# A change to a kernel

A Trainium2 kernel in raw Bass. Each change is traced through the code before it is run; then its result is given, and at the end why.

## The inputs

From the reference program:

~~~python
kernel_name = 'mk_conv_seq_d4_conv_nhwc256_r2_38a86e'
~~~

The reference program's inputs, by name, type and shape:

~~~text
x: float32 [64, 32, 32, 128]
L0_conv_w1: float32 [256, 256]
L0_conv_b1: float32 [256]
L0_conv_w2: float32 [256]
L0_conv_b2: float32 []
L0_conv_w_y: float32 [128]
L1_conv_Wq: float32 [128, 16]
L1_conv_bq: float32 [16]
L1_conv_Wk: float32 [128, 16]
L1_conv_bk: float32 [16]
L1_conv_Wv: float32 [128, 128]
L1_conv_bv: float32 [128]
L1_conv_gamma: float32 []
L2_conv_wq: float32 [128, 16]
L2_conv_bq: float32 [16]
L2_conv_wk: float32 [128, 16]
L2_conv_bk: float32 [16]
L2_conv_wv: float32 [128, 128]
L2_conv_bv: float32 [128]
L3_conv_w1: float32 [256, 256]
L3_conv_b1: float32 [256]
L3_conv_w2: float32 [256]
L3_conv_b2: float32 []
L3_conv_w_y: float32 [128]
~~~

## The kernel

This version passes the check below. Parts that the changes do not touch are left out, as marked.

~~~python
import math
from contextlib import ExitStack
import numpy as np
import concourse.bass as bass
from concourse import mybir
F32 = mybir.dt.float32
F32R = mybir.dt.float32r
ALU = mybir.AluOpType
ACT = mybir.ActivationFunctionType
AX_X = mybir.AxisListType.X
P = 128
SIDE = 32
CELLS = SIDE * SIDE
BATCH = 64
HID = 256
DQK = 16
BANK = 512
def spiral_path():
    cy = cx = SIDE // 2
    path, seen = [], set()
    def visit(ring, y, x):
        if 0 <= y < SIDE and 0 <= x < SIDE and (y, x) not in seen:
            seen.add((y, x))
            path.append((ring, y, x))
# ... lines 25 to 36 left out
LATE, OLD, NEW, STEP, EDGE = range(5)
def neighbours(y, x):
    near = ((y - 1, x), (y + 1, x), (y, x - 1), (y, x + 1))
    return [(a, b) for a, b in near if 0 <= a < SIDE and 0 <= b < SIDE]
# ... lines 41 to 51 left out
RANK, LEVEL, ENDING_CELLS, ORDER = levels_of_cells()
LEVELS = max(LEVEL.values()) + 1
STARTS = [sum(LEVEL[c] < lv and c not in ENDING_CELLS for c in ORDER) for lv in range(LEVELS + 1)]
OWN_LEVEL = [LEVEL[c] for c in ORDER]
CHUNK = 96
TAIL = 114
WINDOW = 452
def chunk_levels():
    first = [0, 2, 6, 8]
    for lv in range(8, TAIL):
        if STARTS[lv + 1] - STARTS[first[-1]] > CHUNK and lv > first[-1]:
            first.append(lv)
    return first + [TAIL]
CHUNKS = chunk_levels()
ENDING = len(CHUNKS) - 1
def chunk_cells(k):
    return slice(STARTS[TAIL], CELLS) if k == ENDING else slice(STARTS[CHUNKS[k]], STARTS[CHUNKS[k + 1]])
def chunk_size(k):
    return chunk_cells(k).stop - chunk_cells(k).start
def chunk_places():
    places, cursor = {ENDING: 0, 0: chunk_size(ENDING)}, 0
    kept = chunk_size(ENDING) + chunk_size(0)
    for k in range(1, ENDING):
        if cursor + chunk_size(k) > WINDOW:
            cursor = 0
        places[k] = kept + cursor
        cursor += chunk_size(k)
    return places, kept + WINDOW
PLACES, ARENA = chunk_places()
PLACE = [PLACES[k] + n for k in range(ENDING + 1) for n in range(chunk_size(k))]
def chunk_places_of(k):
    return slice(PLACES[k], PLACES[k] + chunk_size(k))
def earlier_tenants(k):
    mine = range(PLACES[k], PLACES[k] + chunk_size(k))
    return [e for e in range(1, k) if k < ENDING and set(mine) & set(range(PLACES[e], PLACES[e] + chunk_size(e)))]
def wavefront():
    at = {c: PLACE[n] for n, c in enumerate(ORDER)}
    position = {c: n for n, c in enumerate(ORDER)}
    members = [[c for c in ORDER if LEVEL[c] == lv] for lv in range(LEVELS)]
# ... lines 91 to 93 left out
    for lv, cells in enumerate(members):
        ops = {kind: [] for kind in (LATE, OLD, NEW, STEP, EDGE)}
        by_turn = {}
        def run(kind, key, n, a, b):
            if ops[kind] and ops[kind][-1][0] == key:
                _, n0, k, a0, b0 = ops[kind][-1]
# ... lines 100 to 125 left out
        for (kind, turn), terms in sorted(by_turn.items()):
            for n, a, b in terms:
                run(kind, turn, n, a, b)
        for kind, out in ((LATE, sums_late), (OLD, sums_old), (NEW, sums_new)):
# ... lines 130 to 134 left out
GRID, ENDS, SUMS_LATE, SUMS_OLD, SUMS_NEW, STEPS, EDGES, FIRST_READ, LAST_READ = wavefront()
def level_size(lv):
    return STARTS[lv + 1] - STARTS[lv] + (ENDS[lv] is not None)
def positive(engine, semaphore, value):
    if not isinstance(value, int) or value > 0:
        engine.wait_ge(semaphore, value)
IMAGES = 32
GROUPS = BATCH // IMAGES
HALVES = HID // P
WIDE = max(level_size(lv) for lv in range(LEVELS))
NC = ENDING + 1
LAYERS = 2
JOBS = LAYERS * BATCH
MT = CELLS // P
UNITS = 2 * MT
DEEP = 4
PROBS = 4
ROW_GROUP = P // 2
ROW_GROUPS = [slice(0, ROW_GROUP), slice(ROW_GROUP, P)]
COPIES = 3
LOW_COPY = {"q": 0, "k": 1}
TOP_ROW = 54
LN2 = math.log(2.0)
JOIN = 64
WEIGHED = 36
A, B, BOTH = range(3)
STREAMS = (A, B, BOTH)
SPAN = {A: range(JOIN), B: range(JOIN), BOTH: range(JOIN, LEVELS)}
PICTURES = {A: slice(0, IMAGES), B: slice(IMAGES, BATCH), BOTH: slice(0, BATCH)}
def count(c):
    return PICTURES[c].stop - PICTURES[c].start
def wait_loaded(engine, n, g, k, loaded, refilled, last_filled):
    if n == 0 or k not in FIRST_LOADS:
        engine.wait_ge(loaded[g][k], 16 * (n + 1))
    else:
        engine.wait_ge(refilled[g], 32 * (IMAGES - (g == B)))
        if g == B:
            engine.wait_ge(last_filled, 2)
def levels_done(n, c, lv):
    return n * len(SPAN[c]) + lv + 1 - SPAN[c].start
def late_count(n, c, lv):
    per = [len(SUMS_LATE[v]) for v in SPAN[c]]
    return n * sum(per) + sum(per[:lv - SPAN[c].start])
def step_turns(c, lv):
    return len(STEPS[lv]) * (2 if (c, lv) == (BOTH, JOIN) else 1)
def turn_count(n, c, lv):
    per = [len(SUMS_OLD[v]) + len(SUMS_NEW[v]) + len(EDGES[v]) + (step_turns(c, v) if v > WEIGHED else 0)
           for v in SPAN[c]]
    return n * sum(per) + sum(per[:lv - SPAN[c].start])
def streams_at(lv):
    return (A, B) if lv < JOIN else (BOTH,)
def own_parts(lv):
    n = STARTS[lv + 1] - STARTS[lv]
    return [(0, n, PLACE[STARTS[lv]])] * (n > 0) + ([(n, 1, ENDS[lv])] if ENDS[lv] is not None else [])
def columns(t, c, lv, o=0, k=None):
    n, b = level_size(lv), count(c)
    return t[:, 0:b * n].rearrange("p (b n) -> p b n", b=b)[:, :, o:o + (n if k is None else k)]
def cells(t, c, lv):
    return t[:, PICTURES[c], 0:level_size(lv)]
def first_chunks(lv, first_use):
    return [k for k in range(NC) if min(first_use[chunk_cells(k)]) == lv]
FIRST_LOADS = sorted((k for k in range(NC) if not earlier_tenants(k)),
                     key=lambda k: (min(FIRST_READ[chunk_cells(k)]), -chunk_size(k) if k else -CELLS))
KEPT = sum(chunk_size(k) for k in FIRST_LOADS if k != ENDING)
OPEN = STARTS[CHUNKS[ENDING - 1]]
def is_job(i):
    return 0 <= i < JOBS
def job_layer(i):
    return i // IMAGES % LAYERS
def job_image(i):
    return i // (LAYERS * IMAGES) * IMAGES + i % IMAGES
def half(h):
    return slice(h * BANK, (h + 1) * BANK)
def tile(m):
    return slice(m * P, (m + 1) * P)
def queries_at(g, h):
    return h if g == 0 else 1 - h
def network(nc, ctx, t):
    sb = lambda name, shape, dt=F32: ctx.enter_context(nc.sbuf_tensor(name, shape, dt))
    sem = lambda name: ctx.enter_context(nc.semaphore(name))
    psum = [ctx.enter_context(nc.psum_tensor(f"psum{n}", [P, CELLS], F32)) for n in range(4)]
    inner = [nc.dram_tensor(f"layer{n}_out", [BATCH, P, CELLS], F32, kind="Internal").ap() for n in range(3)]
    scan_in = [t["x_cells"], inner[2]]
    scan_out = [inner[0], t["y_cells"]]
    scan_weights = [[t[f"L{n}_conv_{w}"] for w in ("w1", "b1", "w2", "b2", "w_y")] for n in (0, 3)]
    heads = [[t[f"L1_conv_{w}"] for w in ("Wq", "bq", "Wk", "bk", "Wv", "bv")],
             [t[f"L2_conv_{w}"] for w in ("wq", "bq", "wk", "bk", "wv", "bv")]]
    shift_row = [nc.dram_tensor(f"shift_row{n}", [2, CELLS], F32, kind="Internal").ap() for n in range(2)]
    arena = sb("arena", [P, BATCH, ARENA])
    shared = [sb(f"shared{n}", [P, BATCH * WIDE]) for n in range(4)]
    near = [shared[n][:].rearrange("p (b n) -> p b n", b=BATCH) for n in range(2)]
    hidden = [shared[2 + h][:].rearrange("p (b n) -> p b n", b=BATCH) for h in range(HALVES)]
    w1_own = [sb(f"w1_own{n}", [P, HID]) for n in range(2)]
    w1_sum = [sb(f"w1_sum{n}", [P, HID]) for n in range(2)]
    b1_col = [sb(f"b1_col{n}", [P, HALVES]) for n in range(2)]
    w2_col = [sb(f"w2_col{n}", [P, HALVES]) for n in range(2)]
# ... lines 231 to 265 left out
    def pre(c, lv, h):
        return psum[c if c != BOTH else 3 * (1 - lv % 2)][:, half(h)]
    def step(c, lv):
        return psum[2][:, half(c)] if c != BOTH else psum[1][:, half(lv % 2)]
    scan_weights_in = [sem(f"scan_weights_in{n}") for n in range(2)]
    scan_weights_ready = sem("scan_weights_ready")
    refilled, last_filled, x_tail = [sem(f"refilled{g}") for g in range(GROUPS)], sem("last_filled"), sem("x_tail")
    loaded = [[sem(f"loaded{g}_{k}") for k in range(NC)] for g in range(GROUPS)]
    stored = [[sem(f"stored{g}_{k}") for k in range(NC)] for g in range(GROUPS)]
# ... lines 275 to 277 left out
    weights_turn = sem("weights_turn")
# ... lines 279 to 293 left out
    keys_ready, probs_ready, mixed, out_ready = (sem(n) for n in ("keys_ready", "probs_ready", "mixed", "out_ready"))
    block = ctx.enter_context(nc.Block())
    HEADS_CLEARED = 4 * LAYERS + 2
    HEADS_IN = 16 * ((3 + 3 + 6 + 6 + 2) * LAYERS + 1)
    HEADS_READY = 18
    LOG_TURNS = 11
    @block.sync
    def _(sp):
        def wait_level(g, n, lv):
            c = g if lv < JOIN else BOTH
            sp.wait_ge(updated[c], levels_done(n, c, lv))
        def load(n, g, k):
            for e in earlier_tenants(k):
                sp.wait_ge(stored[g][e], 16 * (n + 1))
                wait_level(g, n, max(LAST_READ[chunk_cells(e)]))
            sp.dma_start(arena[:, PICTURES[g], chunk_places_of(k)],
                         scan_in[n][PICTURES[g], :, chunk_cells(k)].rearrange("b c n -> c b n")
                         ).then_inc(loaded[g][k], 16)
        def store(n, g, k):
            wait_level(g, n, max(OWN_LEVEL[chunk_cells(k)]))
            sp.dma_start(scan_out[n][PICTURES[g], :, chunk_cells(k)].rearrange("b c n -> c b n"),
                         arena[:, PICTURES[g], chunk_places_of(k)]).then_inc(stored[g][k], 16)
        def load_heads():
            sp.wait_ge(heads_cleared, HEADS_CLEARED)
            for n, (wq, bq, wk, bk, wv, bv) in enumerate(heads):
                for g in range(COPIES):
                    rows = slice(DQK * g, DQK * (g + 1))
                    sp.dma_start(wk_rows[n][:, rows], wk).then_inc(heads_in, 16)
                    sp.dma_start(wq_rows[n][:, rows], wq).then_inc(heads_in, 16)
                    for first in (0, ROW_GROUP):
                        rows = slice(first + DQK * g, first + DQK * (g + 1))
                        sp.dma_start(bq_rows[n][rows, :], bq.rearrange("(d a) -> d a", a=1)).then_inc(heads_in, 16)
                        sp.dma_start(bk_rows[n][rows, :], bk.rearrange("(d a) -> d a", a=1)).then_inc(heads_in, 16)
                sp.dma_start(wv_sb[n][:], wv).then_inc(heads_in, 16)
                sp.dma_start(bv_col[n][:], bv.rearrange("(c a) -> c a", a=1)).then_inc(heads_in, 16)
            sp.dma_start(gamma_col[:], t["L1_conv_gamma"].to_broadcast([P, 1])).then_inc(heads_in, 16)
        def load_first_images():
            for k in range(ENDING - 1):
                sp.wait_ge(stored[A][k], 16)
            sp.wait_ge(scan_weights_ready, 2 * (2 + HALVES))
            for i in range(DEEP):
                sp.dma_start(x[i][:, 0:OPEN], inner[0][i, :, 0:OPEN]).then_inc(x_in[i], 16)
        def refill(i):
            if is_job(i) and job_layer(i) == LAYERS - 1 and i < JOBS - 1:
                g, b = i // (LAYERS * IMAGES), job_image(i)
                sp.wait_ge(out_stored[i % DEEP], 16 * (i // DEEP + 1))
                first = PLACES[0]
                sp.dma_start(arena[:, b, first:first + KEPT], inner[LAYERS][b, :, 0:KEPT]).then_inc(refilled[g], 16)
                sp.dma_start(arena[:, b, chunk_places_of(ENDING)], inner[LAYERS][b, :, chunk_cells(ENDING)]
                             ).then_inc(refilled[g], 16)
        def load_image(i):
            if not is_job(i) or i < DEEP:
                return
            if i >= DEEP:
                sp.wait_ge(out_stored[i % DEEP], 16 * (i // DEEP))
            if job_layer(i) > 0:
                e = i - IMAGES
                sp.wait_ge(out_stored[e % DEEP], 16 * (e // DEEP + 1))
            elif i == DEEP:
                for k in (ENDING - 1, ENDING):
                    sp.wait_ge(stored[A][k], 16)
            elif i == LAYERS * IMAGES:
                for k in range(NC):
                    sp.wait_ge(stored[B][k], 16)
            sp.dma_start(x[i % DEEP][:], inner[job_layer(i)][job_image(i), :, :]).then_inc(x_in[i % DEEP], 16)
        def store_image(i):
            if is_job(i):
                sp.wait_ge(out_ready, 2 * i + 2)
                sp.dma_start(inner[job_layer(i) + 1][job_image(i), :, :], x[i % DEEP][:]
                             ).then_inc(out_stored[i % DEEP], 16)
        def swap_queries(i):
            if is_job(i):
                sp.wait_ge(q_ready, i + 1)
                for g in range(2):
                    sp.dma_start(q[i % 3][ROW_GROUPS[g], half(1)].bitcast(F32),
                                 q[i % 3][ROW_GROUPS[1 - g], half(0)].bitcast(F32)).then_inc(q_swapped[i % 2], 16)
        def store_shift(i):
            if is_job(i):
                sp.wait_ge(shift_turned, i + 1)
                positive(sp, shift_placed[i % 2], 48 * (i // 2))
                sp.dma_start(shift_row[i % 2].rearrange("a (m p) -> (a m) p", p=P), turned[i % 2][:]
                             ).then_inc(shift_stored[i % 2], 16)
# ... lines 376 to 392 left out
        with nc.allow_non_contiguous_dma(reason="small weight columns"):
# ... lines 394 to 415 left out
            for g in range(GROUPS):
                for k in range(NC):
                    sp.wait_ge(stored[g][k], 16 * 2)
    @block.gpsimd
    def _(pool):
        for n in range(LAYERS):
            nc.gpsimd.memset(wq_rows[n][:], 0.0).then_inc(heads_cleared, 1)
            nc.gpsimd.memset(wk_rows[n][:], 0.0).then_inc(heads_cleared, 1)
            nc.gpsimd.memset(bq_rows[n][:], 0.0).then_inc(heads_cleared, 1)
            nc.gpsimd.memset(bk_rows[n][:], 0.0).then_inc(heads_cleared, 1)
        nc.gpsimd.memset(ident[:], 0.0).then_inc(heads_cleared, 1)
        pool.wait_ge(heads_cleared, 4 * LAYERS + 1)
        nc.gpsimd.affine_select(out=ident[:], in_=ident[:], compare_op=ALU.not_equal, fill=1.0,
                                base=0, pattern=[[-1, P]], channel_multiplier=1).then_inc(heads_cleared, 1)
        def late_sums(n, c, lv):
            for g in (A, B) if c == BOTH else (c,):
                for k in first_chunks(lv, FIRST_READ):
                    wait_loaded(pool, n, g, k, loaded, refilled, last_filled)
            if lv >= 2:
                for e in STREAMS if c == BOTH else (c,):
                    if lv - 2 in SPAN[e]:
                        pool.wait_ge(pre_ready[e], levels_done(n, e, lv - 2) * HALVES)
            turn = late_count(n, c, lv)
            for o, w, s0, s1 in SUMS_LATE[lv]:
                out = near[lv % 2][:, PICTURES[c], o:o + w]
                if s0 is None:
                    pool.wait_ge(late_ready[c], turn)
                in0 = out if s0 is None else arena[:, PICTURES[c], s0:s0 + w]
                nc.gpsimd.tensor_tensor(out, in0, arena[:, PICTURES[c], s1:s1 + w], ALU.add
                                        ).then_inc(late_ready[c], 1)
                turn += 1
        def split_probs(i, u):
            if is_job(i):
                n = UNITS // 2 * i + u // 2
                pool.wait_ge(probs_rounded, n + 1)
                nc.gpsimd.tensor_tensor(probs_low[n % 2][:], probs[u % PROBS], probs_high[n % 2][:], ALU.subtract
                                        ).then_inc(probs_split, 1)
        def log_sums(i):
# ... lines 454 to 456 left out
            pool.wait_ge(shrink_ready, i + 1)
            nc.gpsimd.tensor_tensor(ratio[:], shrink[i % 2][:], total[i % 2][:], ALU.mult).then_inc(log_turn, 1)
            pool.wait_ge(log_turn, turn + 1)
            nc.gpsimd.tensor_scalar(excess[:], ratio[:], -1.0, None, ALU.add).then_inc(log_turn, 1)
            nc.gpsimd.tensor_tensor(log_sum[:], top[i % 2][:], guess[i % 2][:], ALU.subtract).then_inc(log_turn, 1)
            pool.wait_ge(log_turn, turn + 3)
            nc.gpsimd.tensor_tensor(square[:], excess[:], excess[:], ALU.mult).then_inc(log_turn, 1)
            nc.gpsimd.tensor_scalar(slope[:], excess[:], -0.25, 1.0 / 3.0, ALU.mult, ALU.add).then_inc(log_turn, 1)
            pool.wait_ge(log_turn, turn + 5)
            nc.gpsimd.tensor_tensor(slope[:], slope[:], excess[:], ALU.mult).then_inc(log_turn, 1)
        def shift_values(i):
            if not is_job(i):
# ... lines 469 to 471 left out
            pool.wait_ge(log_turn, turn)
            nc.gpsimd.tensor_scalar(slope[:], slope[:], -0.5, None, ALU.add).then_inc(log_turn, 1)
            nc.gpsimd.tensor_tensor(log_sum[:], log_sum[:], excess[:], ALU.subtract).then_inc(log_turn, 1)
            pool.wait_ge(log_turn, turn + 2)
            nc.gpsimd.tensor_tensor(slope[:], slope[:], square[:], ALU.mult).then_inc(log_turn, 1)
            pool.wait_ge(log_turn, turn + 3)
            nc.gpsimd.tensor_tensor(ratio[:], log_sum[:], slope[:], ALU.subtract).then_inc(log_turn, 1)
            pool.wait_ge(log_turn, turn + 4)
            positive(pool, shift_rows, i - 1)
            nc.gpsimd.tensor_copy(high, ratio[:]).then_inc(log_turn, 1)
            pool.wait_ge(log_turn, turn + 5)
            nc.gpsimd.tensor_tensor(low, ratio[:], high, ALU.subtract).then_inc(shift_ready, 1)
        def scan(n):
            for lv in range(LEVELS):
                for c in streams_at(lv):
                    late_sums(n, c, lv)
# ... lines 488 to 498 left out
    def _(dve):
        def larger_first(n):
            turn = n * 36
            rows = x[DEEP - 1][:, n * HID:(n + 1) * HID]
            part = [x[DEEP - 2][:, tile(m)] for m in range(6)]
            negated = x[DEEP - 2][:, 0:HID]
            nc.vector.tensor_scalar(negated, rows, -1.0, None, ALU.mult).then_inc(weights_turn, 1)
            nc.vector.tensor_scalar(signs[:], w2_col[n][:], -1.0, None, ALU.mult).then_inc(weights_turn, 1)
            dve.wait_ge(weights_turn, turn + 2)
            nc.vector.tensor_tensor(rows, rows, negated, ALU.max).then_inc(weights_turn, 1)
            nc.vector.tensor_tensor(signs[:], signs[:], w2_col[n][:], ALU.max).then_inc(weights_turn, 1)
            turn += 2
            dve.wait_ge(weights_turn, turn + 2)
            nc.vector.tensor_tensor(part[0], rows[:, tile(1)], rows[:, tile(0)], ALU.is_gt).then_inc(weights_turn, 1)
            nc.vector.tensor_tensor(choice[:, 0:1], signs[:, 1:2], signs[:, 0:1], ALU.is_gt).then_inc(weights_turn, 1)
            dve.wait_ge(weights_turn, turn + 4)
            nc.vector.tensor_scalar(part[1], part[0], -1.0, 1.0, ALU.mult, ALU.add).then_inc(weights_turn, 1)
            nc.vector.tensor_scalar(choice[:, 1:2], choice[:, 0:1], -1.0, 1.0, ALU.mult, ALU.add
                                    ).then_inc(weights_turn, 1)
            turn += 6
            for w in (w1_own[n], w1_sum[n]):
                dve.wait_ge(weights_turn, turn)
                first, second = w[:, tile(0)], w[:, tile(1)]
                nc.vector.tensor_tensor(part[2], first, part[1], ALU.mult).then_inc(weights_turn, 1)
                nc.vector.tensor_tensor(part[3], second, part[0], ALU.mult).then_inc(weights_turn, 1)
                nc.vector.tensor_tensor(part[4], first, part[0], ALU.mult).then_inc(weights_turn, 1)
                nc.vector.tensor_tensor(part[5], second, part[1], ALU.mult).then_inc(weights_turn, 1)
                dve.wait_ge(weights_turn, turn + 4)
                nc.vector.tensor_tensor(first, part[2], part[3], ALU.add).then_inc(weights_turn, 1)
                nc.vector.tensor_tensor(second, part[4], part[5], ALU.add).then_inc(weights_turn, 1)
                turn += 6
            for w in (w2_col[n], b1_col[n]):
                dve.wait_ge(weights_turn, turn)
                first, second = w[:, 0:1], w[:, 1:2]
                nc.vector.tensor_tensor(choice[:, 2:3], first, choice[:, 1:2], ALU.mult).then_inc(weights_turn, 1)
                nc.vector.tensor_tensor(choice[:, 3:4], second, choice[:, 0:1], ALU.mult).then_inc(weights_turn, 1)
                nc.vector.tensor_tensor(choice[:, 4:5], first, choice[:, 0:1], ALU.mult).then_inc(weights_turn, 1)
                nc.vector.tensor_tensor(choice[:, 5:6], second, choice[:, 1:2], ALU.mult).then_inc(weights_turn, 1)
                dve.wait_ge(weights_turn, turn + 4)
                nc.vector.tensor_tensor(first, choice[:, 2:3], choice[:, 3:4], ALU.add).then_inc(weights_turn, 1)
                nc.vector.tensor_tensor(second, choice[:, 4:5], choice[:, 5:6], ALU.add).then_inc(weights_turn, 1)
                turn += 6
            dve.wait_ge(weights_turn, turn)
            big, small = w2_col[n][:, 0:1], w2_col[n][:, 1:2]
            nc.vector.tensor_scalar(w2_ratio[n][:], big, 0.0, None, ALU.is_equal).then_inc(weights_turn, 1)
            dve.wait_ge(weights_turn, turn + 1)
            nc.vector.tensor_tensor(w2_ratio[n][:], w2_ratio[n][:], big, ALU.add).then_inc(weights_turn, 1)
            dve.wait_ge(weights_turn, turn + 2)
            nc.vector.reciprocal(w2_ratio[n][:], w2_ratio[n][:]).then_inc(weights_turn, 1)
            dve.wait_ge(weights_turn, turn + 3)
            nc.vector.tensor_tensor(w2_ratio[n][:], w2_ratio[n][:], small, ALU.mult).then_inc(weights_turn, 1)
            dve.wait_ge(weights_turn, turn + 4)
        def prepare_scan(n):
            dve.wait_ge(scan_weights_in[n], 16 * 9)
            larger_first(n)
            nc.vector.tensor_scalar(w1_sum[n][:], w1_sum[n][:], 0.25, None, ALU.mult).then_inc(scan_weights_ready, 1)
            nc.vector.tensor_tensor(b2wy[n][:], b2wy[n][:], wy_col[n][:], ALU.mult).then_inc(scan_weights_ready, 1)
            for h in range(HALVES):
                nc.vector.tensor_scalar(w2wy[n][h][:], w2wy[n][h][:], w2_col[n][:, h:h + 1], None,
                                        ALU.mult).then_inc(scan_weights_ready, 1)
            dve.wait_ge(scan_weights_ready, (n + 1) * (2 + HALVES))
        def prepare_heads():
            dve.wait_ge(heads_in, HEADS_IN)
            nc.vector.tensor_copy(ident_r[:], ident[:]).then_inc(heads_ready, 1)
            nc.vector.tensor_tensor(bv_col[0][:], bv_col[0][:], gamma_col[:], ALU.mult).then_inc(heads_ready, 1)
            nc.vector.tensor_scalar(wv_sb[0][:], wv_sb[0][:], gamma_col[:], None, ALU.mult).then_inc(heads_ready, 1)
            turn = 3
            for a, g in LOW_COPY.items():
                first = slice(DQK * g, DQK * (g + 1))
                second = slice(ROW_GROUP + DQK * g, ROW_GROUP + DQK * (g + 1))
                nc.vector.tensor_reduce(low_rows[a][:], ident[:, first], AX_X, ALU.add).then_inc(heads_ready, 1)
                nc.vector.tensor_reduce(other_rows[:], ident[:, second], AX_X, ALU.add).then_inc(heads_ready, 1)
                turn += 2
# ... lines 572 to 595 left out
        def old_sums(n, c, lv):
# ... lines 597 to 599 left out
                    if lv - 2 in SPAN[e]:
                        dve.wait_ge(updated[e], levels_done(n, e, lv - 2))
            for m, (o, w, s0, s1) in enumerate(SUMS_OLD[lv]):
                out = near[lv % 2][:, PICTURES[c], o:o + w]
                if s0 is None and m > 0:
                    dve.wait_ge(near_turn[c], turn_count(n, c, lv) + m)
                in0 = out if s0 is None else arena[:, PICTURES[c], s0:s0 + w]
                nc.vector.tensor_tensor(out, in0, arena[:, PICTURES[c], s1:s1 + w], ALU.add
                                        ).then_inc(near_turn[c], 1)
        def new_sums(n, c, lv):
            if lv <= WEIGHED:
                dve.wait_ge(updated[c], levels_done(n, c, lv - 1))
            turn = turn_count(n, c, lv)
            done = len(SUMS_OLD[lv])
            for o, w, s0, s1 in SUMS_NEW[lv]:
                out = near[lv % 2][:, PICTURES[c], o:o + w]
                if s0 is None and done > 0:
                    dve.wait_ge(near_turn[c], turn + done)
                in0 = out if s0 is None else arena[:, PICTURES[c], s0:s0 + w]
                in1 = arena[:, PICTURES[c], s1:s1 + w]
                if lv <= WEIGHED:
                    nc.vector.tensor_tensor(out, in0, in1, ALU.add).then_inc(near_turn[c], 1)
                else:
                    nc.vector.scalar_tensor_tensor(out, in1, b2wy[n][:], in0, ALU.add, ALU.add
                                                   ).then_inc(near_turn[c], 1)
                done += 1
            for o, w, near_cells in EDGES[lv]:
                out = near[lv % 2][:, PICTURES[c], o:o + w]
                if done > 0:
                    dve.wait_ge(near_turn[c], turn + done)
                nc.vector.tensor_scalar(out, out, 4.0 / near_cells, None, ALU.mult).then_inc(near_turn[c], 1)
                done += 1
        def sums(n, c, lv):
            old_sums(n, c, lv)
            new_sums(n, c, lv)
        def weigh(n, c, lv):
            dve.wait_ge(tanh_ready[c], levels_done(n, c, lv) * HALVES)
            nc.vector.scalar_tensor_tensor(cells(hidden[0], c, lv), cells(hidden[1], c, lv), w2_ratio[n][:],
                                           cells(hidden[0], c, lv), ALU.mult, ALU.add).then_inc(weighed[c], 1)
# ... lines 639 to 650 left out
                    nc.vector.scalar_tensor_tensor(out, columns(step(e, lv - 1), e, lv - 1, s1, w), factor, out,
                                                   ALU.mult, ALU.add).then_inc(near_turn[c], 1)
                    done += 1
        def update(n, c, lv):
            dve.wait_ge(step_ready[c], levels_done(n, c, lv))
            for o, w, place in own_parts(lv):
                own = arena[:, PICTURES[c], place:place + w]
                ins = nc.vector.scalar_tensor_tensor(own, columns(step(c, lv), c, lv, o, w), b2wy[n][:], own,
                                                     ALU.add, ALU.add)
            ins.then_inc(updated[c], 1)
        def scan(n):
            weigh(n, A, 0)
            for c in (A, B):
                old_sums(n, c, 1)
            for lv in range(WEIGHED):
                for c in (A, B):
                    update(n, c, lv)
                    new_sums(n, c, lv + 1)
                    if c == A:
                        weigh(n, B, lv)
                    elif lv + 1 < WEIGHED:
                        weigh(n, A, lv + 1)
                    if lv + 2 <= WEIGHED:
                        old_sums(n, c, lv + 2)
                    else:
                        sums(n, c, lv + 2)
                if (n, lv) == (0, 20):
                    prepare_scan(1)
            for lv in range(WEIGHED, JOIN - 1):
                for c in (A, B):
                    add_steps(n, c, lv + 1)
                    update(n, c, lv)
                    if lv + 2 < JOIN:
                        sums(n, c, lv + 2)
            sums(n, BOTH, JOIN)
            add_steps(n, BOTH, JOIN)
            for c in (A, B):
                update(n, c, JOIN - 1)
            for lv in range(JOIN, LEVELS):
                if lv + 1 < LEVELS:
                    sums(n, BOTH, lv + 1)
                    add_steps(n, BOTH, lv + 1)
                update(n, BOTH, lv)
# ... lines 694 to 718 left out
        def take_shift(i):
            if is_job(i):
                dve.wait_ge(shift_rows, i + 1)
                positive(dve, shift_stored[i % 2], 16 * (i // 2))
                nc.vector.tensor_copy(turned[i % 2][:], misc_ps[0:2 * MT, 0:P]).then_inc(shift_turned, 1)
# ... lines 724 to 729 left out
        def low_values(i):
            if is_job(i):
                dve.wait_ge(v_rounded, i + 1)
                nc.vector.tensor_tensor(v_low[i % 2][:], misc_ps, v_high[i % 2][:], ALU.subtract
                                        ).then_inc(v_ready, 1)
        def guess_log(i):
            if is_job(i):
                dve.wait_ge(row_summed, MT * (i + 1))
                nc.vector.tensor_scalar(guess[i % 2][:], total[i % 2][:].bitcast(mybir.dt.int32), LN2 / 2.0**23,
                                        -(127.0 - 0.043) * LN2, ALU.mult, ALU.add).then_inc(guess_ready, 1)
        def output(i, h):
            if is_job(i):
                dve.wait_ge(mixed, UNITS * i + MT * (h + 1))
                nc.vector.scalar_tensor_tensor(x[i % DEEP][:, half(h)], mix_ps, bv_col[job_layer(i)][:],
                                               x[i % DEEP][:, half(h)], ALU.add, ALU.add).then_inc(out_ready, 1)
        def attention(j, s):
            if s == 1:
# ... lines 747 to 770 left out
    def _(act):
        def squash(n, c, lv):
            for h in range(HALVES):
                act.wait_ge(pre_ready[c], (levels_done(n, c, lv) - 1) * HALVES + h + 1)
                nc.scalar.activation(cells(hidden[h], c, lv), columns(pre(c, lv, h), c, lv), ACT.Tanh,
                                     bias=b1_col[n][:, h:h + 1]).then_inc(tanh_ready[c], 1)
        def exponentials(i, u):
            if is_job(i):
                act.wait_ge(keys_ready, UNITS * i + u + 1)
                if u % 2 == 0:
                    positive(act, mixed, UNITS * i + u - PROBS + 1)
# ... lines 782 to 784 left out
        def row_sums(i, m):
            if is_job(i):
                act.wait_ge(row_max, MT * i + m + 1)
                nc.scalar.activation(rows_ps[m % 2][:], rows_ps[m % 2][:], ACT.Exp, bias=top[i % 2][:, m:m + 1],
                                     accum_out=total[i % 2][:, m:m + 1]).then_inc(row_summed, 1)
        def values(i, h):
            if is_job(i):
                act.wait_ge(v_raw, 2 * i + h + 1)
                if h == 0:
                    nc.scalar.activation(v[i % 2], misc_ps, ACT.Copy).then_inc(v_ready, 1)
                else:
                    nc.scalar.activation(v_high[i % 2][:], misc_ps, ACT.Copy).then_inc(v_rounded, 1)
        def shrink_sums(i):
            if is_job(i):
                act.wait_ge(guess_ready, i + 1)
                nc.scalar.activation(shrink[i % 2][:], guess[i % 2][:], ACT.Exp, scale=-1.0).then_inc(shrink_ready, 1)
        def attention(j, s):
# ... lines 802 to 808 left out
        def load_scan_weights(n):
            w1, b1, w2, b2, w_y = scan_weights[n]
            act.dma_start(w1_own[n][:], w1[0:P, :]).then_inc(scan_weights_in[n], 16)
            act.dma_start(w1_sum[n][:], w1[P:2 * P, :]).then_inc(scan_weights_in[n], 16)
            with nc.allow_non_contiguous_dma(reason="small weight columns"):
                act.dma_start(b1_col[n][:], b1.rearrange("(h p) -> p h", p=P)).then_inc(scan_weights_in[n], 16)
                act.dma_start(w2_col[n][:], w2.rearrange("(h p) -> p h", p=P)).then_inc(scan_weights_in[n], 16)
                for h in range(HALVES):
                    act.dma_start(w2wy[n][h][:], w_y.rearrange("(a c) -> a c", a=1).to_broadcast([P, P])
                                  ).then_inc(scan_weights_in[n], 16)
                act.dma_start(wy_col[n][:], w_y.rearrange("(c a) -> c a", a=1)).then_inc(scan_weights_in[n], 16)
                act.dma_start(b2wy[n][:], b2.to_broadcast([P, 1])).then_inc(scan_weights_in[n], 16)
        def load_weight_rows(n):
            act.dma_start(x[DEEP - 1][:, n * HID:(n + 1) * HID], scan_weights[n][2].rearrange("(a c) -> a c", a=1).to_broadcast([P, HID])
                          ).then_inc(scan_weights_in[n], 16)
        def fill_first_images():
            for i in range(DEEP):
                for k in (ENDING - 1, ENDING):
                    nc.scalar.activation(x[i][:, chunk_cells(k)], arena[:, i, chunk_places_of(k)], ACT.Copy
                                         ).then_inc(x_tail, 1)
        def fill_last_picture():
            i = JOBS - 1
            first = PLACES[0]
            act.wait_ge(out_ready, 2 * i + 1)
            nc.scalar.activation(arena[:, job_image(i), first:first + KEPT], x[i % DEEP][:, 0:KEPT], ACT.Copy
                                 ).then_inc(last_filled, 1)
            act.wait_ge(out_ready, 2 * i + 2)
            nc.scalar.activation(arena[:, job_image(i), chunk_places_of(ENDING)], x[i % DEEP][:, chunk_cells(ENDING)],
                                 ACT.Copy).then_inc(last_filled, 1)
        with nc.allow_non_contiguous_dma(reason="rows to all partitions"):
            load_scan_weights(0)
            load_weight_rows(0)
            load_scan_weights(1)
            load_weight_rows(1)
        act.wait_ge(scan_weights_in[0], 16 * 9)
        for lv in range(LEVELS):
            for c in streams_at(lv):
                squash(0, c, lv)
        act.wait_ge(updated[BOTH], len(SPAN[BOTH]))
        fill_first_images()
        act.wait_ge(heads_in, HEADS_IN)
        act.wait_ge(scan_weights_in[1], 16 * 9)
        for j in range(-3, JOBS + 1):
            for s in range(MT):
                attention(j, s)
        fill_last_picture()
        act.wait_ge(mixed, UNITS * JOBS)
        for lv in range(LEVELS):
            for c in streams_at(lv):
                squash(1, c, lv)
    @block.tensor
    def _(pe):
        def own_products(n, c, lv):
            for g in (A, B) if c == BOTH else (c,):
                for k in first_chunks(lv, OWN_LEVEL):
                    wait_loaded(pe, n, g, k, loaded, refilled, last_filled)
            for h in range(HALVES):
                for m, (o, w, place) in enumerate(own_parts(lv)):
                    nc.tensor.matmul(columns(pre(c, lv, h), c, lv, o, w), w1_own[n][:, tile(h)],
                                     arena[:, PICTURES[c], place:place + w], start=(m == 0), stop=False,
                                     skip_group_check=True)
        def near_products(n, c, lv):
            if lv == 0:
                pe.wait_ge(late_ready[c], late_count(n, c, 1))
            else:
                pe.wait_ge(near_turn[c], turn_count(n, c, lv + 1))
            for h in range(HALVES):
                nc.tensor.matmul(columns(pre(c, lv, h), c, lv), w1_sum[n][:, tile(h)],
                                 cells(near[lv % 2], c, lv), start=False, stop=True,
                                 skip_group_check=True).then_inc(pre_ready[c], 1)
        def steps(n, c, lv):
            if c != BOTH:
                positive(pe, updated[c], levels_done(n, c, lv - 1))
            if lv < WEIGHED:
                pe.wait_ge(weighed[c], n * WEIGHED + lv + 1)
                nc.tensor.matmul(columns(step(c, lv), c, lv), w2wy[n][0][:], cells(hidden[0], c, lv),
                                 start=True, stop=True).then_inc(step_ready[c], 1)
                return
            for h in range(HALVES):
                pe.wait_ge(tanh_ready[c], (levels_done(n, c, lv) - 1) * HALVES + h + 1)
                mm = nc.tensor.matmul(columns(step(c, lv), c, lv), w2wy[n][h][:], cells(hidden[h], c, lv),
                                      start=(h == 0), stop=(h == HALVES - 1))
            mm.then_inc(step_ready[c], 1)
        def scan(n):
            own_products(n, A, 0)
            near_products(n, A, 0)
            own_products(n, B, 0)
            for lv in range(WEIGHED):
                steps(n, A, lv)
                near_products(n, B, lv)
                own_products(n, A, lv + 1)
                steps(n, B, lv)
                near_products(n, A, lv + 1)
                own_products(n, B, lv + 1)
            near_products(n, B, WEIGHED)
            for lv in range(WEIGHED, JOIN):
                for c in (A, B):
                    steps(n, c, lv)
                    if lv + 1 < JOIN:
                        own_products(n, c, lv + 1)
                        near_products(n, c, lv + 1)
            own_products(n, BOTH, JOIN)
            for lv in range(JOIN, LEVELS):
                near_products(n, BOTH, lv)
                steps(n, BOTH, lv)
                if lv + 1 < LEVELS:
                    own_products(n, BOTH, lv + 1)
# ... lines 916 to 939 left out
        def mix(i, u):
            if not is_job(i):
                return
            h, m = u // MT, u % MT
            if u == 0:
                pe.wait_ge(v_ready, 2 * i + 2)
            if m == 0:
                positive(pe, out_ready, 2 * i + h)
            t = tile(m // 2)
            if m % 2 == 0:
                pe.wait_ge(probs_ready, UNITS * i + u + 1)
                nc.tensor.matmul(mix_ps, v[i % 2][:, t], probs[u % PROBS], start=(m == 0), stop=False
                                 ).then_inc(mixed, 1)
            else:
                n = UNITS // 2 * i + u // 2
                pe.wait_ge(probs_rounded, n + 1)
                nc.tensor.matmul(mix_ps, v_high[i % 2][:, t], probs_high[n % 2][:], start=False, stop=False)
                nc.tensor.matmul(mix_ps, v_low[i % 2][:, t], probs_high[n % 2][:], start=False, stop=False)
                pe.wait_ge(probs_split, n + 1)
                nc.tensor.matmul(mix_ps, v_high[i % 2][:, t], probs_low[n % 2][:], start=False, stop=(m == MT - 1)
                                 ).then_inc(mixed, 1)
# ... lines 961 to 972 left out
        def project_queries(i):
            if not is_job(i):
                return
            pe.wait_ge(k_ready, i + 1)
            for g in range(2):
                mm = nc.tensor.matmul(misc_ps[ROW_GROUPS[g], :], wq_rows[job_layer(i)][:], x[i % DEEP][:, half(g)],
                                      start=True, stop=True)
            mm.then_inc(q_raw, 1)
# ... lines 981 to 1006 left out
            if s == 6:
                project_keys(j + 3)
            if s == 7:
                project_queries(j + 3)
            for u in (2 * s - 2, 2 * s - 1):
                mix(j + u // UNITS, u % UNITS)
        pe.wait_ge(scan_weights_ready, 2 + HALVES)
        scan(0)
        pe.wait_ge(heads_ready, HEADS_READY)
        pe.wait_ge(updated[BOTH], len(SPAN[BOTH]))
        for j in range(-3, JOBS + 1):
            for s in range(MT):
                attention(j, s)
        pe.wait_ge(scan_weights_ready, 2 * (2 + HALVES))
        pe.wait_ge(out_ready, 2 * JOBS)
        scan(1)
def build(nc, t):
    with ExitStack() as ctx:
        network(nc, ctx, t)
def kernel(**inputs):
    import concourse.bacc as bacc
    from concourse.bass_utils import run_bass_kernel_spmd
    arrays = {n: np.asarray(a) for n, a in inputs.items()}
    x = arrays.pop("x").reshape(BATCH, CELLS, P)[:, GRID, :]
    arrays["x_cells"] = np.ascontiguousarray(x.transpose(0, 2, 1))
    for n in ("L0_conv_b2", "L3_conv_b2", "L1_conv_gamma"):
        arrays[n] = arrays[n].reshape(1, 1)
    nc = bacc.Bacc("TRN2", target_bir_lowering=False, num_devices=1)
    t = {n: nc.dram_tensor(n, a.shape, F32, kind="ExternalInput").ap() for n, a in arrays.items()}
    t["y_cells"] = nc.dram_tensor("y_cells", [BATCH, P, CELLS], F32, kind="ExternalOutput").ap()
    build(nc, t)
    got = run_bass_kernel_spmd(nc, [arrays], core_ids=[0]).results[0]["y_cells"]
    y = np.empty((BATCH, CELLS, P), np.float32)
    y[:, GRID, :] = got.transpose(0, 2, 1)
    return y.reshape(BATCH, SIDE, SIDE, P)
~~~

## The check

Each version is built for the chip and then run in the instruction-level simulator with its race detector on. The run must end, and the outputs must be finite and agree with the reference within bounds. A version can fail by a data race, a semaphore race, a deadlock, NaN or inf, wrong values, a read of memory that it has not written, or a refusal by the build. The simulator fills memory that was never written with NaN and refuses most reads of bytes that still belong to an earlier tile. The race detector takes semaphore waits and drains, with what follows from them, as order. Queue order serves between TensorE's matmuls and transposes, except in the row-tile case below; on another engine it does not order a compute instruction's write after an earlier compute instruction's read, whatever the distance. It also counts as data races, when nothing orders them, two engines on one PSUM bank and 32-partition quadrant, reads included; two matmuls from different row tiles of one tiling mode into one bank and quadrant; and two Pool instructions in which different Q7 cores both read or both write the same 16 partitions, the cores being counted from each operand's start partition. A wait on an engine's compute instruction covers its earlier compute instructions. Most reads of SBUF or PSUM bytes last written under another tensor's name are refused, padding included.

## Change 1, to the kernel above

~~~diff
--- before.py
+++ after.py
@@ -78,9 +78,10 @@
         cursor += chunk_size(k)
     return places, kept + WINDOW
 PLACES, ARENA = chunk_places()
-PLACE = [PLACES[k] + n for k in range(ENDING + 1) for n in range(chunk_size(k))]
-def chunk_places_of(k):
-    return slice(PLACES[k], PLACES[k] + chunk_size(k))
+PLACE = [k * CELLS + n for k in range(ENDING + 1) for n in range(chunk_size(k))]
+def chunk_of_images(k, base, first, images):
+    n = chunk_size(k)
+    return slice(base + first * n, base + (first + images) * n)
 def earlier_tenants(k):
     mine = range(PLACES[k], PLACES[k] + chunk_size(k))
     return [e for e in range(1, k) if k < ENDING and set(mine) & set(range(PLACES[e], PLACES[e] + chunk_size(e)))]
@@ -167,9 +168,9 @@
     if n == 0 or k not in FIRST_LOADS:
         engine.wait_ge(loaded[g][k], 16 * (n + 1))
     else:
-        engine.wait_ge(refilled[g], 32 * (IMAGES - (g == B)))
+        engine.wait_ge(refilled[g], 16 * len(FIRST_LOADS) * (IMAGES - (g == B)))
         if g == B:
-            engine.wait_ge(last_filled, 2)
+            engine.wait_ge(last_filled, len(FIRST_LOADS))
 def levels_done(n, c, lv):
     return n * len(SPAN[c]) + lv + 1 - SPAN[c].start
 def late_count(n, c, lv):
@@ -214,13 +215,16 @@
     sem = lambda name: ctx.enter_context(nc.semaphore(name))
     psum = [ctx.enter_context(nc.psum_tensor(f"psum{n}", [P, CELLS], F32)) for n in range(4)]
     inner = [nc.dram_tensor(f"layer{n}_out", [BATCH, P, CELLS], F32, kind="Internal").ap() for n in range(3)]
-    scan_in = [t["x_cells"], inner[2]]
-    scan_out = [inner[0], t["y_cells"]]
     scan_weights = [[t[f"L{n}_conv_{w}"] for w in ("w1", "b1", "w2", "b2", "w_y")] for n in (0, 3)]
     heads = [[t[f"L1_conv_{w}"] for w in ("Wq", "bq", "Wk", "bk", "Wv", "bv")],
              [t[f"L2_conv_{w}"] for w in ("wq", "bq", "wk", "bk", "wv", "bv")]]
     shift_row = [nc.dram_tensor(f"shift_row{n}", [2, CELLS], F32, kind="Internal").ap() for n in range(2)]
-    arena = sb("arena", [P, BATCH, ARENA])
+    arena = sb("arena", [P, BATCH * ARENA])
+    def chunk_block(k):
+        return arena[:, chunk_of_images(k, BATCH * PLACES[k], 0, BATCH)].rearrange("p (b n) -> p b n", b=BATCH)
+    def spot(c, place, w):
+        k, n = divmod(place, CELLS)
+        return chunk_block(k)[:, PICTURES[c], n:n + w]
     shared = [sb(f"shared{n}", [P, BATCH * WIDE]) for n in range(4)]
     near = [shared[n][:].rearrange("p (b n) -> p b n", b=BATCH) for n in range(2)]
     hidden = [shared[2 + h][:].rearrange("p (b n) -> p b n", b=BATCH) for h in range(HALVES)]
@@ -306,13 +310,23 @@
             for e in earlier_tenants(k):
                 sp.wait_ge(stored[g][e], 16 * (n + 1))
                 wait_level(g, n, max(LAST_READ[chunk_cells(e)]))
-            sp.dma_start(arena[:, PICTURES[g], chunk_places_of(k)],
-                         scan_in[n][PICTURES[g], :, chunk_cells(k)].rearrange("b c n -> c b n")
-                         ).then_inc(loaded[g][k], 16)
+            if n == 0:
+                sp.dma_start(arena[:, chunk_of_images(k, BATCH * PLACES[k], g * IMAGES, IMAGES)],
+                             t["x_cells"][:, chunk_of_images(k, BATCH * chunk_cells(k).start, g * IMAGES, IMAGES)]
+                             ).then_inc(loaded[g][k], 16)
+            else:
+                sp.dma_start(chunk_block(k)[:, PICTURES[g], :],
+                             inner[LAYERS][PICTURES[g], :, chunk_cells(k)].rearrange("b c n -> c b n")
+                             ).then_inc(loaded[g][k], 16)
         def store(n, g, k):
             wait_level(g, n, max(OWN_LEVEL[chunk_cells(k)]))
-            sp.dma_start(scan_out[n][PICTURES[g], :, chunk_cells(k)].rearrange("b c n -> c b n"),
-                         arena[:, PICTURES[g], chunk_places_of(k)]).then_inc(stored[g][k], 16)
+            if n == 0:
+                sp.dma_start(inner[0][PICTURES[g], :, chunk_cells(k)].rearrange("b c n -> c b n"),
+                             chunk_block(k)[:, PICTURES[g], :]).then_inc(stored[g][k], 16)
+            else:
+                sp.dma_start(t["y_cells"][:, chunk_of_images(k, BATCH * chunk_cells(k).start, g * IMAGES, IMAGES)],
+                             arena[:, chunk_of_images(k, BATCH * PLACES[k], g * IMAGES, IMAGES)]
+                             ).then_inc(stored[g][k], 16)
         def load_heads():
             sp.wait_ge(heads_cleared, HEADS_CLEARED)
             for n, (wq, bq, wk, bk, wv, bv) in enumerate(heads):
@@ -337,10 +351,9 @@
             if is_job(i) and job_layer(i) == LAYERS - 1 and i < JOBS - 1:
                 g, b = i // (LAYERS * IMAGES), job_image(i)
                 sp.wait_ge(out_stored[i % DEEP], 16 * (i // DEEP + 1))
-                first = PLACES[0]
-                sp.dma_start(arena[:, b, first:first + KEPT], inner[LAYERS][b, :, 0:KEPT]).then_inc(refilled[g], 16)
-                sp.dma_start(arena[:, b, chunk_places_of(ENDING)], inner[LAYERS][b, :, chunk_cells(ENDING)]
-                             ).then_inc(refilled[g], 16)
+                for k in FIRST_LOADS:
+                    sp.dma_start(chunk_block(k)[:, b, :], inner[LAYERS][b, :, chunk_cells(k)]
+                                 ).then_inc(refilled[g], 16)
         def load_image(i):
             if not is_job(i) or i < DEEP:
                 return
@@ -440,8 +453,8 @@
                 out = near[lv % 2][:, PICTURES[c], o:o + w]
                 if s0 is None:
                     pool.wait_ge(late_ready[c], turn)
-                in0 = out if s0 is None else arena[:, PICTURES[c], s0:s0 + w]
-                nc.gpsimd.tensor_tensor(out, in0, arena[:, PICTURES[c], s1:s1 + w], ALU.add
+                in0 = out if s0 is None else spot(c, s0, w)
+                nc.gpsimd.tensor_tensor(out, in0, spot(c, s1, w), ALU.add
                                         ).then_inc(late_ready[c], 1)
                 turn += 1
         def split_probs(i, u):
@@ -527,7 +540,9 @@
                 nc.vector.tensor_tensor(first, part[2], part[3], ALU.add).then_inc(weights_turn, 1)
                 nc.vector.tensor_tensor(second, part[4], part[5], ALU.add).then_inc(weights_turn, 1)
                 turn += 6
-            for w in (w2_col[n], b1_col[n]):
+            dve.wait_ge(weights_turn, turn)
+            nc.vector.tensor_scalar(w1_sum[n][:], w1_sum[n][:], 0.25, None, ALU.mult).then_inc(scan_weights_ready, 1)
+            for w in (b1_col[n], w2_col[n]):
                 dve.wait_ge(weights_turn, turn)
                 first, second = w[:, 0:1], w[:, 1:2]
                 nc.vector.tensor_tensor(choice[:, 2:3], first, choice[:, 1:2], ALU.mult).then_inc(weights_turn, 1)
@@ -551,7 +566,6 @@
         def prepare_scan(n):
             dve.wait_ge(scan_weights_in[n], 16 * 9)
             larger_first(n)
-            nc.vector.tensor_scalar(w1_sum[n][:], w1_sum[n][:], 0.25, None, ALU.mult).then_inc(scan_weights_ready, 1)
             nc.vector.tensor_tensor(b2wy[n][:], b2wy[n][:], wy_col[n][:], ALU.mult).then_inc(scan_weights_ready, 1)
             for h in range(HALVES):
                 nc.vector.tensor_scalar(w2wy[n][h][:], w2wy[n][h][:], w2_col[n][:, h:h + 1], None,
@@ -603,8 +617,8 @@
                 out = near[lv % 2][:, PICTURES[c], o:o + w]
                 if s0 is None and m > 0:
                     dve.wait_ge(near_turn[c], turn_count(n, c, lv) + m)
-                in0 = out if s0 is None else arena[:, PICTURES[c], s0:s0 + w]
-                nc.vector.tensor_tensor(out, in0, arena[:, PICTURES[c], s1:s1 + w], ALU.add
+                in0 = out if s0 is None else spot(c, s0, w)
+                nc.vector.tensor_tensor(out, in0, spot(c, s1, w), ALU.add
                                         ).then_inc(near_turn[c], 1)
         def new_sums(n, c, lv):
             if lv <= WEIGHED:
@@ -615,8 +629,8 @@
                 out = near[lv % 2][:, PICTURES[c], o:o + w]
                 if s0 is None and done > 0:
                     dve.wait_ge(near_turn[c], turn + done)
-                in0 = out if s0 is None else arena[:, PICTURES[c], s0:s0 + w]
-                in1 = arena[:, PICTURES[c], s1:s1 + w]
+                in0 = out if s0 is None else spot(c, s0, w)
+                in1 = spot(c, s1, w)
                 if lv <= WEIGHED:
                     nc.vector.tensor_tensor(out, in0, in1, ALU.add).then_inc(near_turn[c], 1)
                 else:
@@ -654,7 +668,7 @@
         def update(n, c, lv):
             dve.wait_ge(step_ready[c], levels_done(n, c, lv))
             for o, w, place in own_parts(lv):
-                own = arena[:, PICTURES[c], place:place + w]
+                own = spot(c, place, w)
                 ins = nc.vector.scalar_tensor_tensor(own, columns(step(c, lv), c, lv, o, w), b2wy[n][:], own,
                                                      ALU.add, ALU.add)
             ins.then_inc(updated[c], 1)
@@ -824,23 +838,22 @@
         def fill_first_images():
             for i in range(DEEP):
                 for k in (ENDING - 1, ENDING):
-                    nc.scalar.activation(x[i][:, chunk_cells(k)], arena[:, i, chunk_places_of(k)], ACT.Copy
+                    nc.scalar.activation(x[i][:, chunk_cells(k)], chunk_block(k)[:, i, :], ACT.Copy
                                          ).then_inc(x_tail, 1)
         def fill_last_picture():
             i = JOBS - 1
-            first = PLACES[0]
             act.wait_ge(out_ready, 2 * i + 1)
-            nc.scalar.activation(arena[:, job_image(i), first:first + KEPT], x[i % DEEP][:, 0:KEPT], ACT.Copy
-                                 ).then_inc(last_filled, 1)
-            act.wait_ge(out_ready, 2 * i + 2)
-            nc.scalar.activation(arena[:, job_image(i), chunk_places_of(ENDING)], x[i % DEEP][:, chunk_cells(ENDING)],
-                                 ACT.Copy).then_inc(last_filled, 1)
+            for k in sorted(FIRST_LOADS):
+                if k == ENDING:
+                    act.wait_ge(out_ready, 2 * i + 2)
+                nc.scalar.activation(chunk_block(k)[:, job_image(i), :], x[i % DEEP][:, chunk_cells(k)], ACT.Copy
+                                     ).then_inc(last_filled, 1)
         with nc.allow_non_contiguous_dma(reason="rows to all partitions"):
             load_scan_weights(0)
             load_weight_rows(0)
             load_scan_weights(1)
             load_weight_rows(1)
-        act.wait_ge(scan_weights_in[0], 16 * 9)
+        act.wait_ge(weights_turn, 24)
         for lv in range(LEVELS):
             for c in streams_at(lv):
                 squash(0, c, lv)
@@ -865,7 +878,7 @@
             for h in range(HALVES):
                 for m, (o, w, place) in enumerate(own_parts(lv)):
                     nc.tensor.matmul(columns(pre(c, lv, h), c, lv, o, w), w1_own[n][:, tile(h)],
-                                     arena[:, PICTURES[c], place:place + w], start=(m == 0), stop=False,
+                                     spot(c, place, w), start=(m == 0), stop=False,
                                      skip_group_check=True)
         def near_products(n, c, lv):
             if lv == 0:
@@ -891,8 +904,10 @@
             mm.then_inc(step_ready[c], 1)
         def scan(n):
             own_products(n, A, 0)
+            pe.wait_ge(scan_weights_ready, n * (2 + HALVES) + 1)
             near_products(n, A, 0)
             own_products(n, B, 0)
+            pe.wait_ge(scan_weights_ready, (n + 1) * (2 + HALVES))
             for lv in range(WEIGHED):
                 steps(n, A, lv)
                 near_products(n, B, lv)
@@ -1010,7 +1025,7 @@
                 project_queries(j + 3)
             for u in (2 * s - 2, 2 * s - 1):
                 mix(j + u // UNITS, u % UNITS)
-        pe.wait_ge(scan_weights_ready, 2 + HALVES)
+        pe.wait_ge(weights_turn, 12)
         scan(0)
         pe.wait_ge(heads_ready, HEADS_READY)
         pe.wait_ge(updated[BOTH], len(SPAN[BOTH]))
@@ -1028,14 +1043,17 @@
     from concourse.bass_utils import run_bass_kernel_spmd
     arrays = {n: np.asarray(a) for n, a in inputs.items()}
     x = arrays.pop("x").reshape(BATCH, CELLS, P)[:, GRID, :]
-    arrays["x_cells"] = np.ascontiguousarray(x.transpose(0, 2, 1))
+    arrays["x_cells"] = np.concatenate([x[:, chunk_cells(k), :].transpose(2, 0, 1).reshape(P, -1)
+                                        for k in range(NC)], axis=1)
     for n in ("L0_conv_b2", "L3_conv_b2", "L1_conv_gamma"):
         arrays[n] = arrays[n].reshape(1, 1)
     nc = bacc.Bacc("TRN2", target_bir_lowering=False, num_devices=1)
     t = {n: nc.dram_tensor(n, a.shape, F32, kind="ExternalInput").ap() for n, a in arrays.items()}
-    t["y_cells"] = nc.dram_tensor("y_cells", [BATCH, P, CELLS], F32, kind="ExternalOutput").ap()
+    t["y_cells"] = nc.dram_tensor("y_cells", [P, BATCH * CELLS], F32, kind="ExternalOutput").ap()
     build(nc, t)
     got = run_bass_kernel_spmd(nc, [arrays], core_ids=[0]).results[0]["y_cells"]
     y = np.empty((BATCH, CELLS, P), np.float32)
-    y[:, GRID, :] = got.transpose(0, 2, 1)
+    for k in range(NC):
+        part = got[:, chunk_of_images(k, BATCH * chunk_cells(k).start, 0, BATCH)]
+        y[:, GRID[chunk_cells(k)], :] = part.reshape(P, BATCH, chunk_size(k)).transpose(1, 2, 0)
     return y.reshape(BATCH, SIDE, SIDE, P)
~~~

### Trace

1. The diff, hunk by hunk:
- `PLACE` becomes `k * CELLS + n`; `chunk_places_of` gives way to `chunk_of_images`.
- `wait_loaded`: the counts become `16 * len(FIRST_LOADS) * (IMAGES - (g == B))` and `len(FIRST_LOADS)`.
- `arena` becomes `[P, BATCH * ARENA]`, viewed by `chunk_block(k)` and `spot(c, place, w)`.
- `load`, `store`, `refill`: the arena side and both external DRAM tensors become chunk-major.
- `late_sums`, `old_sums`, `new_sums`, `update`, `own_products`: arena operands go through `spot`.
- `larger_first`: the 0.25 multiply of `w1_sum` moves in after the w1 loop, and `b1_col` goes before `w2_col`.
- `fill_first_images`, `fill_last_picture`: chunk views, one copy per chunk.
- ScalarE's start wait becomes `weights_turn, 24`. TensorE's becomes `weights_turn, 12`, with two waits on `scan_weights_ready` inside `scan`.
- The host packs `x_cells` and unpacks `y_cells`, now `[P, BATCH * CELLS]`.

2. Encoding of places. Does a level's own run cross chunks? Chunks are cut at level starts, so `PLACE[STARTS[lv]]` and its n cells stay inside one chunk. `divmod(place, CELLS)` gives (k, n) back because every chunk is smaller than 1024 cells. Runs that used to touch across a chunk edge now have a gap in their codes. `run` and `wavefront` are partly left out, but the turn counts come from the lengths of the resulting lists, so a split run changes both sides of each wait together.

3. Shapes. `chunk_block(k)` is 64·n columns viewed as (b, n). `spot` gives [128, count, w], the same shape as `near[...][:, PICTURES[c], o:o+w]`. Dim 0 still steps one arena row, so partitions are legal. The arena's size in bytes is unchanged.

4. Host packing. `x[:, cells, :].transpose(2, 0, 1).reshape(P, -1)` has order (b, n) per chunk, starting at column 64·`chunk_cells(k).start`. The load reads columns base + g·32·n to base + (g+1)·32·n, which matches. The unpacking inverts this for `y_cells`. This part closes.

5. Refill counts. Each image issues one DMA per entry of `FIRST_LOADS`, each adding 16. Group A has 32 images, group B 31, since the last is filled by ScalarE. The wait value 16·len·(32 or 31) matches, and `last_filled` gets len(`FIRST_LOADS`) increments. No hang arises here.

6. The DVE weight turns, n = 0, counted by hand:
- `negated` gives 1 and `signs` gives 2; wait 2; the two max operations give 3 and 4.
- `turn` = 2; wait 4; the two `is_gt` give 5 and 6; wait 6; `part[1]` gives 7 and `choice[:, 1:2]` gives 8; `turn` = 8.
- `w1_own`: wait 8; `part[2]` to `part[5]` give 9, 10, 11, 12; `dve.wait_ge(weights_turn, turn + 4)` is 12; then `tensor_tensor(first, part[2], part[3], ALU.add)` gives 13 and the write of `second` gives 14; `turn` = 14.
- `w1_sum`: 15 to 18, then the writes give 19 and 20; `turn` = 20. The moved multiply waits 20 and increments `scan_weights_ready` to 1.
- `b1_col`: the products give 21 to 24, the writes of its two columns give 25 and 26.
- `w2_col`: 27 to 30, then 31 and 32; the ratio operations give 33 to 36. The total of 36 agrees with `turn = n * 36`.

7. Does TensorE's `pe.wait_ge(weights_turn, 12)` cover `w1_own[0]`? `scan(0)` begins with `own_products(n, A, 0)`, whose matmuls take `w1_own[n][:, tile(h)]` as stationary operand. Its only further waits are those of `wait_loaded` on `loaded[A][k]`, which are DMAs of x. At value 12 only the four products into `part[2]` to `part[5]` are complete. The writes into `w1_own[0][:, tile(0)]` and `[:, tile(1)]` are increments 13 and 14. The new wait `scan_weights_ready, n * (2 + HALVES) + 1` would cover them, but it stands after `own_products`. The old wait, `scan_weights_ready` at 2 + HALVES = 4, came after everything. The matmul read and the VectorE write of the same SBUF bytes are therefore unordered. The Trainium skill's overview states that the engines run in parallel and are ordered only through semaphores.

8. Does ScalarE's wait of 24 cover `b1_col[0]`? `squash` reads `b1_col[n][:, h:h + 1]`, whose writes are 25 and 26. It also waits `pre_ready`, which follows from TensorE's wait on `scan_weights_ready` ≥ 1, an instruction placed after turn 20 and before turn 21. Neither reaches 26. This is a second unordered pair of the same kind.

9. For scan 1 TensorE keeps `scan_weights_ready, 2 * (2 + HALVES)` before `scan(1)`, so both new inner waits are already met. In scan 0 the second inner wait asks for 4, reached by the moved multiply, `b2wy` and two `w2wy`, before any `steps`. No circular wait appears, since `larger_first(0)` depends on DMAs and its own turns.

10. Arena reuse. `load` for group g waits `stored[g][e]` only for the same g. Formerly each image owned its own strip, so the groups never met. Now A of chunk k occupies 64·P_k to 64·P_k + 32·n_k, and B of chunk e occupies 64·P_e + 32·n_e to 64·(P_e + n_e). Can these meet? After the cursor wraps to 0, chunk k starts where chunk 1 starts. If n_k exceeds n_1, A of k writes over the start of B of chunk 1. Chunk 1 spans levels 2 to 5, later chunks run up to 96 cells, so this is likely. `load` for A has no wait on `stored[B][1]`, and the DMA page of the Trainium skill says that two DMAs are ordered only by a completion semaphore. The order of calls in the `sync` block is left out, so this counts as probable only. `refill` for group A raises the same question against B of later tenants.

11. Ranking. The earliest is step 7. TensorE's first matmuls read `w1_own[0]` with only 12 turns awaited, while its writes are turns 13 and 14; no schedule adds an order. Step 8 follows shortly after, and step 10 comes later. Values could also go wrong if the read wins, but the race detector reports the unordered pair first. The forecast is a data race on `w1_own0` in SBUF between VectorE and TensorE.

Verdict before the run: it fails with a data race (chance of passing: 3 in 100).

### Result

The version failed with a data race.

~~~text
RaceCondition: Single-core race (core 0)
READ(w1_own0) without proper synchronization with prior op WRITE(w1_own0) which is DVE instruction #13, but this READ is only synchronized with DVE instructions through #12.
Prior Instruction I-9724 : DVE TensorTensor wait:S[weights_turn]>=12 out=[dt.float32@w1_own0_set:[[256, 128], [1, 128]]] in=[dt.float32@x2_set+256:[[1024, 128], [1, 128]], dt.float32@x2_set+384:[[1024, 128], [1, 128]]] op=AluOpType.add  update:S[weights_turn]++1
Current Instruction I-34546 :  PE Matmult wait:S[loaded0_0]>=16 out=[dt.float32@psum0_set:[[1024, 128], [1, 512]]] in=[dt.float32@arena_set+1792:[[32768, 128], [32, 32], [1, 16]], dt.float32@w1_own0_set:[[256, 128], [1, 128]]] start_tensor_calc=True stop_tensor_calc=False tile_size=(128, 128) tile_position=(0, 0) 
~~~

## Trying a fix

Step 7 found it: the message's DVE instruction #13, waiting `weights_turn` >= 12, is the addition into `w1_own0`, while the `Matmult` is ordered only through #12. TensorE needs 14, since both column halves are read. Step 8's slip is the same: ScalarE waits 24, but `b1_col[0]` is finished at 26.

~~~diff
--- before.py
+++ after.py
@@ -854,5 +854,5 @@
             load_scan_weights(1)
             load_weight_rows(1)
-        act.wait_ge(weights_turn, 24)
+        act.wait_ge(weights_turn, 26)
         for lv in range(LEVELS):
             for c in streams_at(lv):
@@ -1026,5 +1026,5 @@
             for u in (2 * s - 2, 2 * s - 1):
                 mix(j + u // UNITS, u % UNITS)
-        pe.wait_ge(weights_turn, 12)
+        pe.wait_ge(weights_turn, 14)
         scan(0)
         pe.wait_ge(heads_ready, HEADS_READY)
~~~

Increments 13 and 14 write the halves of `w1_own[0]`, and 25 and 26 those of `b1_col[0]`. VectorE itself waits 14 and 26 before its next increment, so no uncounted increment races these waits, and neither adds a cycle. The main risk is step 10: with chunk-major blocks, a load for group A may overwrite group B bytes of an earlier tenant whose store is not awaited. That fault, if real, now shows, and it is more likely than not. Chance of passing: 36 in 100.

The patched version passed the check.

The run confirms that 14 on TensorE and 26 on ScalarE pass, though neither line was run alone and the patched version was not run on a chip. The patch cures the fault and adds no more order than the reads need. It gives up only TensorE's overlap with turns 13 and 14 and ScalarE's with 25 and 26; the early start stays. The forecast's "more likely than not" on step 10, which leaned on left-out call order, was not borne out: no such race was reported. No further place to mend shows in the printed lines.

## Why change 1 failed

A wait on a semaphore orders a reader behind the increments that it counts and what is ordered before them. Where nothing else orders the two, the awaited value has to reach the last write of the bytes that are read. The rule comes from the message, and the Trainium skill's architecture overview agrees. Before the change, `pe.wait_ge(scan_weights_ready, 2 + HALVES)` stood before `scan(0)` and protected both tensors. A chip could multiply with weights not yet rearranged (not run).

The trace in hindsight. The forecast before the first run was right. Step 7 decided it, on the counts of step 6. Step 8's second fault was not reported but follows from the printed code; the patched version no longer has it. Step 10 rested on the left-out call order in the `sync` block. The patched version keeps the chunk-major arena and raised no race, so the check found no unordered access there; why is not printed. Step 2 leaned on the left-out `run` and `wavefront`, and the pass supports its conclusion.

To carry over. When a wait for finished preparation is swapped for an intermediate count of the same preparation, number every increment up to the last write of the bytes that are read, and compare it with the new value. Check also that any later, stronger wait stands before the first reader.
